# A change to a kernel

A Trainium2 kernel in Tile for eight cores. Each change is traced through the code before it is run; then its result is given, and at the end why.

## The inputs

From the reference program:

~~~python
kernel_name = 'mk_macaron_d1_jaxref_r4_767e16'
_drawn_inputs = setup_float32
def setup_float32(seed: int=0):
    np.random.seed(seed)
    _w = jnp.asarray
    def _L0_attn_setup():
        import jax, jax.numpy as jnp
        import numpy as np
        EMBED = 256
        HEADS = 16
        key = jax.random.key(0)
        ks = jax.random.split(key, 6)
        N, S = (1, 1024)
        half = EMBED // 2
        x = jax.random.normal(ks[0], (N, S, EMBED), dtype=jnp.float32)
        Wq = jax.random.normal(ks[1], (half, half), dtype=jnp.float32) * 0.02
        Wk = jax.random.normal(ks[2], (half, half), dtype=jnp.float32) * 0.02
        Wv = jax.random.normal(ks[3], (half, half), dtype=jnp.float32) * 0.02
        Wo = jax.random.normal(ks[4], (EMBED, half), dtype=jnp.float32) * 0.02
        bo = jnp.zeros((EMBED,), dtype=jnp.float32)
        return {'x': x, 'Wq': Wq, 'Wk': Wk, 'Wv': Wv, 'Wo': Wo, 'bo': bo}
    _L0_attn_in = _L0_attn_setup()
    def _L0_ffn_setup():
        import jax, jax.numpy as jnp
        import numpy as np
        B, N, D = (4, 512, 256)
        SPARSITY = 0.01
        key = jax.random.key(0)
        k1, k2, k3 = jax.random.split(key, 3)
        x = jax.random.normal(k1, (B, N, D), dtype=jnp.float32)
        spatial = jax.random.normal(k2, (D, D), dtype=jnp.float32) * 0.02
        freq = jnp.fft.fft(spatial, axis=-1)
        k = int(D * SPARSITY)
        mag = jnp.abs(freq)
        kth = jax.lax.top_k(mag, k)[0][:, -1:]
        w_sparse = jnp.where(mag >= kth, freq, 0.0 + 0j)
        bias = jax.random.normal(k3, (D,), dtype=jnp.float32) * 0.01
        return {'x': x, 'w_freq_real': jnp.real(w_sparse).astype(jnp.float32), 'w_freq_imag': jnp.imag(w_sparse).astype(jnp.float32), 'bias': bias}
    _L0_ffn_in = _L0_ffn_setup()
    _d = {'L0_attn_x': _L0_attn_in['x'], 'L0_attn_Wq': _L0_attn_in['Wq'], 'L0_attn_Wk': _L0_attn_in['Wk'], 'L0_attn_Wv': _L0_attn_in['Wv'], 'L0_attn_Wo': _L0_attn_in['Wo'], 'L0_attn_bo': _L0_attn_in['bo'], 'L0_ffn_w_freq_real': _L0_ffn_in['w_freq_real'], 'L0_ffn_w_freq_imag': _L0_ffn_in['w_freq_imag'], 'L0_ffn_bias': _L0_ffn_in['bias']}
    _x0 = _d['L0_attn_x']
    _d['L0_attn_x'] = jax.random.normal(jax.random.fold_in(jax.random.key(0), 1), (8, 512, 256), dtype=_x0.dtype)
    del _x0
    return _d
def setup_float32(seed=0):
    import zlib
    import numpy as np
    out = dict(_drawn_inputs(seed))
    spreads = {'L0_attn_bo': (0.0, 0.1)}
    factors = {'L0_attn_Wq': 8.0,
     'L0_attn_Wk': 8.0,
     'L0_attn_Wv': 8.0,
     'L0_attn_Wo': 8.0,
     'L0_ffn_bias': 6.884}
    for name, (base, spread) in spreads.items():
        noise = np.random.default_rng([zlib.crc32(name.encode()), seed]).standard_normal(out[name].shape)
        drawn = base * np.exp(spread * noise) if base else spread * noise
        out[name] = jnp.asarray(drawn.astype(out[name].dtype))
    for name, factor in factors.items():
        out[name] = (out[name] * factor).astype(out[name].dtype)
    return out
def setup_inputs():
    return {k: jnp.asarray(v).astype(jnp.bfloat16) for k, v in setup_float32(0).items()}
~~~

## The kernel

This version passes the check below. Lines that stand in the diff are not repeated here, as marked.

~~~python
import numpy as np
import ml_dtypes
import concourse.bass as bass
import concourse.tile as tile
from concourse import mybir
BF = mybir.dt.bfloat16
F32 = mybir.dt.float32
ALU = mybir.AluOpType
ACTF = mybir.ActivationFunctionType
PSUM = bass.MemoryType.PSUM
S, D, HD = 512, 256, 128
EPS = 1e-5
BANK = 2048
SAFE_LO, SAFE_HI = 2.0**-90, 2.0**90
def input_shard_spec():
    return {"L0_attn_x": (("core_a", "core_b", "hbm"), None, None)}
def _dft_table():
    n = np.arange(256)
    th = 2.0 * np.pi * ((n[:128, None] * n[None, :]) % 256) / 256.0
    c, s = np.cos(th), np.sin(th)
    cz = c.copy()
    cz[0] = 0.0
    (ce, co), (se, so), (ze, zo) = ((m[:, 0::2], m[:, 1::2]) for m in (c, s, cz))
    return np.concatenate([ce, se, -ce, co, so, -co, -so, ze, zo], axis=1).astype(ml_dtypes.bfloat16)
def _small_table():
    p = np.arange(128)
    diags = [np.diag(((p % 32) // 8 == j).astype(np.float64)) for j in range(4)]
    rows = np.zeros((128, 256))
    rows[0, :] = 0.5
    rows[1, 128:] = 1.0
    first = np.zeros((128, 256))
    first[0, :] = 1.0
    return np.concatenate([np.eye(128), rows, first] + diags, axis=1).astype(ml_dtypes.bfloat16)
def kernel(tc, ins, outs):
    nc = tc.nc
    x_in, out = ins["L0_attn_x"], outs[0]
    dft = nc.inline_tensor(_dft_table(), "dft_table")
    small = nc.inline_tensor(_small_table(), "small_table")
    head_rows = nc.inline_tensor(np.repeat(np.eye(16), 8, axis=0).astype(np.float32), "head_rows")
    groups = [list(range(8))]
    ET = mybir.EngineType
    with (
        tc.sbuf_pool(name="const", bufs=1) as cp,
        tc.sbuf_pool(name="work", bufs=1) as wp,
        tc.sbuf_pool(name="ptiles", bufs=12) as pp,
        tc.sbuf_pool(name="tail", bufs=2) as tp,
        tc.sbuf_pool(name="exact", bufs=1) as xp,
        tc.tile_pool(name="psum", bufs=1, space=PSUM) as ps,
        tc.manual_schedule(engines={ET.PE, ET.Activation, ET.DVE, ET.Pool}),
    ):
        def bank(name, b, shape, dtype=F32):
            return ps.tile(shape, dtype, name=name, offset=b * BANK)
        nc.scalar.preload_act_table_set("natural_log_exp_and_others")
        cs = cp.tile([128, 9, 128], BF, name="cs")
        w = [cp.tile([128, 2, D], BF, name=f"w{i}") for i in range(2)]
        xs = [cp.tile([128, 2, D], BF, name=f"xs{h}") for h in range(2)]
# ... lines 57 to 84 stand in the diff
        bias_b = cp.tile([128, D], BF, name="bias_b")
        nc.sync.dma_start(out=bias_b[:], in_=ins["L0_ffn_bias"][None, :].to_broadcast((128, D)))
        ident = sm[:, 0:128]
        selectors = (sm[:, 128:256], sm[:, 256:384])
        first_row = sm[:, 384:640]
# ... lines 90 to 96 stand in the diff
        nc.vector.memset(off[:], 0.0)
        nc.vector.memset(ones[:], 1.0)
        mean = cp.tile([128, 128], BF, name="mean")
        nc.vector.memset(mean[:], 1.0 / 256)
        bo_f = cp.tile([128, 2], F32, name="bo_f")
        nc.gpsimd.tensor_copy(out=bo_f[:], in_=bo_c[:])
        rowc = cp.tile([128, D], BF, name="rowc")
# ... lines 104 to 110 stand in the diff
        mm_w = [wp.tile([128, D], BF, name=f"mm_w{i}") for i in range(2)]
        womat = wp.tile([128, 2 * D], BF, name="womat")
        wqm = wp.tile([128, 512], BF, name="wqm")
        wkvt = wp.tile([128, 2, HD], BF, name="wkvt")
        mmc = [wp.tile([128, D], BF, name=f"mmc{i}") for i in range(2)]
        fold = [[wp.tile([128, D], BF, name=f"fold{i}{e}") for e in range(2)] for i in range(2)]
# ... lines 117 to 122 stand in the diff
        x1ct = wp.tile([128, 2, S], BF, name="x1ct")
        z2t = [wp.tile([128, n], BF, name=f"z2t_{i}") for i, n in enumerate((128, 128, 256))]
        kt_s = [wp.tile([128, n], BF, name=f"kt_{i}") for i, n in enumerate((128, 128, 256))]
        qm = [wp.tile([128, 4, 128], BF, name=f"qm{b}") for b in range(4)]
        mv1 = [wp.tile([128, 2, 2], F32, name=f"mv1_{h}") for h in range(2)]
        rs1 = [wp.tile([128, 2], F32, name=f"rs1_{h}") for h in range(2)]
        def z2t_of(t):
            return z2t[t][:] if t < 2 else z2t[2][:, (t - 2) * 128 : (t - 1) * 128]
        def k_of(t):
            return kt_s[t][:] if t < 2 else kt_s[2][:, (t - 2) * 128 : (t - 1) * 128]
        def rstd(dst, var, on_act=True):
            if on_act:
                nc.scalar.activation(dst, var, ACTF.Ln, bias=eps_t[0 : dst.shape[0], :])
# ... lines 136 to 142 stand in the diff
            return lambda: nc.vector.bn_aggr(out=dst, in_=st[:])
        def xhat(t):
            h, n = divmod(t, 2)
            nc.vector.tensor_scalar(
                out=z1[t][:], in0=xs[h][:, n, :], scalar1=mv1[h][:, n, 0:1], scalar2=rs1[h][:, n : n + 1],
                op0=ALU.subtract, op1=ALU.mult,
            )
        def mm(out_, lhsT, rhs, start, stop, **kw):
            nc.tensor.matmul(out_, lhsT=lhsT, rhs=rhs, start=start, stop=stop, skip_group_check=True, **kw)
        wps = bank("wps", 7, [128, 512])
# ... lines 153 to 158 stand in the diff
        nc.scalar.activation(rowc[0:1, :], rows[0:1, :], ACTF.Identity, bias=negm[:])
        pa = [bank(f"pa{i}", i, [128, 2, 256]) for i in range(2)]
        for e in range(2):
            for ot in range(2):
                mm(pa[ot][:, e, :], fold[0][e][:, ot * 128 : ot * 128 + 128], cs[:, 3 * e : 3 * e + 2, :], e == 0, False)
        for ot in range(2):
            for e in range(2):
                mm(
# ... lines 167 to 181 stand in the diff
                out=xc[t][:], in0=xs[h][:, n, :], scalar1=mv1[h][:, n, 0:1], scalar2=1.0, op0=ALU.subtract, op1=ALU.mult
            )
        xcentred(0)
        xcentred(1)
        natural = [
            (at[ot][:].rearrange("p (c m t) -> p t c m", c=2, t=2), pa[ot][:].rearrange("p t (c m) -> p t c m", c=2))
# ... lines 188 to 204 stand in the diff
            mm(dst, selectors[with_bo][:, 0:qn], rows[:], False, False)
        def x1_main(t, dst, stop, q0=0, qn=128):
            h, n = divmod(t, 2)
            for dt in range(2):
                mm(dst, z1t[h][:, dt, n * 128 + q0 : n * 128 + q0 + qn], mm_w[dt][:], False, stop and dt == 1)
        def heat(n, b, name):
            ph = bank(name, b, [128, 512])
# ... lines 212 to 222 stand in the diff
            for jt in range(2):
# ... lines 224 to 241 stand in the diff
                dst = xt[h][:, dt, n * 128 : n * 128 + 128]
                mm(dst, xc[t][:, dt * 128 : dt * 128 + 128], ident, n == 0 and dt == 0, False)
                mm(dst, rowc[:, dt * 128 : dt * 128 + 128], selectors[0], False, False)
        def xt_main(h, c0, cn):
            for dt in range(2):
                for kt in range(2):
                    mm(
                        xt[h][:, dt, c0 : c0 + cn], mmc[kt][:, dt * 128 : dt * 128 + 128],
                        z1t[h][:, kt, c0 : c0 + cn], False, kt == 1,
                    )
        def square(i, src):
            nc.scalar.activation(sq[i][:], src, ACTF.Square)
        def variance(i, b):
            pv = bank(f"pvar{i}", b, [128, rsb[i].shape[1]])
            for dt in range(2):
                mm(pv[:], mean[:], sq[i][:, dt, :], dt == 0, dt == 1)
# ... lines 258 to 278 stand in the diff
            for j in range(2):
                jj = 2 * i + j
# ... lines 281 to 301 stand in the diff
            if u >= len(units):
                return
            b, kts, ip = units[u]
            q0, qn = blocks[b]
            e = bank(f"e{u}", 2 * slots[u], [128, 2, 512])
            for n, kt in enumerate(kts):
                for a in range(2):
                    rsl = slice(32 * (2 * ip + a), 32 * (2 * ip + a) + 32)
                    mm(
                        e[:, a, n * 4 * qn : (n + 1) * 4 * qn].rearrange("p (j q) -> p j q", j=4), k_of(kt)[rsl, :],
                        qm[q0 // 128][rsl, :, q0 % 128 : q0 % 128 + qn], n == 0, True,
                    )
            p = pp.tile([128, 2, 512], BF, name="p", tag="p")
            pieces = len(kts) if u == len(units) - 1 else 1
            for c in range(pieces):
                csl = slice(c * 512 // pieces, (c + 1) * 512 // pieces)
                nc.scalar.activation(p[:, :, csl], e[:, :, csl], ACTF.Exp, scale=0.25)
            pts[u] = p
# ... lines 320 to 326 stand in the diff
                for a in range(2):
                    for j in range(4):
# ... lines 329 to 376 stand in the diff
                mm(pwm[:, et * 128 : et * 128 + 128], wo[:, et, :], ident, et == 0, True)
            for et in range(2):
# ... lines 379 to 387 stand in the diff
            nc.vector.tensor_tensor(
                out=att[0:qn], in0=o9[:, :, 0:8], in1=rd[0:qn, :].unsqueeze(2).to_broadcast((qn, 16, 8)), op=ALU.mult
            )
            inside = tp.tile([128, 16], F32, name="inside", tag="inside")
            nc.gpsimd.tensor_scalar(
                out=inside[0:qn, :], in0=rd[0:qn, :], scalar1=SAFE_LO, scalar2=SAFE_HI, op0=ALU.max, op1=ALU.min
            )
            nc.gpsimd.tensor_tensor(out=off[0:qn, b, :], in0=rd[0:qn, :], in1=inside[0:qn, :], op=ALU.subtract)
            return att
        def att_t(b, att, bk):
            qn = blocks[b][1]
            pat = bank(f"pat{b}", bk, [128, 128], BF)
            nc.tensor.transpose(pat[:, 0:qn], att[0:qn].rearrange("p h e -> p (h e)"), ident[0:qn, 0:qn])
            atts = tp.tile([128, 128], BF, name="atts", tag="atts")
            nc.vector.tensor_copy(out=atts[:, 0:qn], in_=pat[:, 0:qn])
            return atts
        pxs = {}
        def finish_pre(b, bk):
            q0, qn = blocks[b]
            t, o = divmod(q0, 128)
            if b == last:
                px = [bank(f"px{b}_{i}", bk + i, [128, D])[0:qn, :] for i in range(2)]
            else:
                both = bank(f"px{b}", bk, [128, 2, D])
                px = [both[0:qn, i, :] for i in range(2)]
            x1_pre(t, px[0], True, True, o, qn)
            x1_main(t, px[0], False, o, qn)
            for dt in range(2):
                mm(px[1], x1ct[:, dt, q0 : q0 + qn], mm_w[dt][:], b == last and dt == 0, False)
            pxs[b] = px
        def finish_a(b, atts):
            qn = blocks[b][1]
            px = pxs[b]
            for i in range(2):
                mm(px[i], atts[:, 0:qn], womat[:, i * D : (i + 1) * D], False, True)
            st3 = tp.tile([128, 6], F32, name="st3", tag="st3")
            mv3 = tp.tile([128, 2], F32, name="mv3", tag="mv3")
            rs3 = tp.tile([128, 1], F32, name="rs3", tag="rs3")
            x2h = tp.tile([128, D], F32, name="x2h", tag="x2h")
            nc.vector.bn_stats(out=st3[0:qn, :], in_=px[0])
            nc.vector.bn_aggr(out=mv3[0:qn, :], in_=st3[0:qn, :])
            rstd(rs3[0:qn, :], mv3[0:qn, 1:2], b == last)
            nc.vector.tensor_add(out=x2h[0:qn, :], in0=px[0], in1=hb[0:qn, :])
            return b, rs3, x2h
        def exchange(src, dst, repeat="R p f -> S p R f"):
            with tc.collective(replica_groups=groups, shared_outs=[dst[:]], sems=1) as cc:
                (recv,) = cc.sems
                inc = cc.remote_dma_broadcast_einops(dst[:], src[:], remote_sem=recv, repeat=repeat)
                cc.wait_inc(recv, inc, acquire=[dst[:]])
        evs = [wp.tile([qn, 8, D + 2 * (b == last)], BF, name=f"ev{b}") for b, (_, qn) in enumerate(blocks)]
        def finish_b(b, rs3, x2h):
            q0, qn = blocks[b]
            px = pxs.pop(b)
            w = D + 2 * (b == last)
            ob = wp.tile([qn, w], BF, name=f"ob{b}")
            if b == last:
                pf = bank("pf", 3, [128, 80])
                junk = wp.tile([qn, 80], BF, name="junk")
                mm(pf[0:qn, :], ones[:, 0:qn], off[:].rearrange("p b h -> p (b h)"), True, True)
                nc.scalar.activation(
                    junk[:], pf[0:qn, :], ACTF.Identity, accum_out=ob[:, D:w].bitcast(F32)
                )
            nc.vector.scalar_tensor_tensor(
                out=ob[:, 0:D], in0=px[1], scalar=rs3[0:qn, :], in1=x2h[0:qn, :], op0=ALU.mult, op1=ALU.add
            )
            ev = evs[b]
            inc = cc.remote_dma_broadcast_einops(ev[:], ob[:], remote_sem=cc.sems[b], repeat="R p f -> S p R f")
            cc.wait_inc(cc.sems[b], inc, acquire=[ev[:]])
            nc.sync.dma_start(out=out[:, q0 : q0 + qn, :].rearrange("r p d -> p r d"), in_=ev[:, :, 0:D])
        def exact():
            hm = xp.tile([128, 16], F32, name="hm")
            xob = xp.tile([128, 4, D], BF, name="xob")
            xev = xp.tile([128, 8, 4, D], BF, name="xev")
            nc.sync.dma_start(out=hm[:], in_=head_rows[:, :])
            qa = xp.tile([128, 4, 128], BF, name="qa")
            ka = xp.tile([128, S], BF, name="ka")
            vx = xp.tile([128, 4, HD], BF, name="vx")
            acc = xp.tile([128, 4, 128], F32, name="acc")
            qh = xp.tile([128, 4, 128], BF, name="qh")
            for i, (k0, kn) in enumerate(((0, 128), (128, 128), (256, 256))):
                nc.scalar.copy(out=ka[:, k0 : k0 + kn], in_=kt_s[i][:])
            nc.gpsimd.memset(acc[:], 0.0)
            for i in range(2):
                nc.gpsimd.tensor_copy(
                    out=vx[:, 2 * i : 2 * i + 2, :].rearrange("p t (h e) -> p t h e", e=8), in_=va[i][:, :, :, 0:8]
                )
            for b in range(4):
                nc.gpsimd.tensor_tensor(out=qa[:, b, :], in0=qm[b][:, 0, :], in1=qm[b][:, 1, :], op=ALU.add)
                for j in (2, 3):
                    nc.gpsimd.tensor_tensor(out=qa[:, b, :], in0=qa[:, b, :], in1=qm[b][:, j, :], op=ALU.add)
            with tc.For_i(0, 16) as h:
                rows_h = hm[:, bass.ds(h, 1)]
                nc.vector.tensor_scalar(out=qh[:], in0=qa[:], scalar1=rows_h, scalar2=None, op0=ALU.mult)
                for b in range(4):
                    e = bank(f"xe{b}", b % 2, [128, S])
                    mm(e[:], qh[:, b, :], ka[:], True, True)
                    top = xp.tile([128, 1], F32, name=f"top{b}")
                    den = xp.tile([128, 1], F32, name=f"den{b}")
                    pe = xp.tile([128, S], F32, name=f"pe{b}")
                    pn = xp.tile([128, S], BF, name=f"pn{b}")
                    pnt = xp.tile([128, 4, 128], BF, name=f"pnt{b}")
                    nc.vector.tensor_reduce(out=top[:], in_=e[:], op=ALU.max, axis=mybir.AxisListType.X)
                    nc.vector.tensor_scalar(out=top[:], in0=top[:], scalar1=-0.25, scalar2=None, op0=ALU.mult)
                    nc.scalar.activation(pe[:], e[:], ACTF.Exp, bias=top[:], scale=0.25, accum_out=den[:])
                    nc.vector.reciprocal(out=den[:], in_=den[:])
                    nc.vector.tensor_scalar(out=pn[:], in0=pe[:], scalar1=den[:], scalar2=None, op0=ALU.mult)
                    pt_ = bank(f"xt{b}", 2 + b % 2, [128, 4, 128], BF)
                    for kt in range(4):
                        nc.tensor.transpose(pt_[:, kt, :], pn[:, kt * 128 : kt * 128 + 128], ident)
                    nc.vector.tensor_copy(out=pnt[:], in_=pt_[:])
                    po = bank(f"xo{b}", 4 + b % 2, [128, 128])
                    for kt in range(4):
                        mm(po[:], vx[:, kt, :], pnt[:, kt, :], kt == 0, kt == 3)
                    nc.vector.scalar_tensor_tensor(
                        out=acc[:, b, :], in0=po[:], scalar=rows_h, in1=acc[:, b, :], op0=ALU.mult, op1=ALU.add
                    )
            for b in range(4):
                att = xp.tile([128, 128], BF, name=f"xatt{b}")
                nc.vector.tensor_copy(out=att[:], in_=acc[:, b, :])
                px = bank(f"xpx{b}", 7, [128, 2, D])
                x1_pre(b, px[:, 0, :], True, True)
                x1_main(b, px[:, 0, :], False)
                for dt in range(2):
                    mm(px[:, 1, :], x1ct[:, dt, b * 128 : b * 128 + 128], mm_w[dt][:], False, False)
                for i in range(2):
                    mm(px[:, i, :], att[:], womat[:, i * D : (i + 1) * D], False, True)
                st = xp.tile([128, 6], F32, name=f"xst{b}")
                mv = xp.tile([128, 2], F32, name=f"xmv{b}")
                rs = xp.tile([128, 1], F32, name=f"xrs{b}")
                x2h = xp.tile([128, D], F32, name=f"xx2h{b}")
                nc.vector.bn_stats(out=st[:], in_=px[:, 0, :])
                nc.vector.bn_aggr(out=mv[:], in_=st[:])
                rstd(rs[:], mv[:, 1:2])
                nc.vector.tensor_add(out=x2h[:], in0=px[:, 0, :], in1=hb[:])
                nc.vector.scalar_tensor_tensor(
                    out=xob[:, b, :], in0=px[:, 1, :], scalar=rs[:], in1=x2h[:], op0=ALU.mult, op1=ALU.add
                )
            exchange(xob, xev, "R p b f -> S p R b f")
            for b in range(4):
                nc.sync.dma_start(
# ... lines 528 to 541 stand in the diff
                    emit_e(u + 4)
                if u == 31:
                    emit_av(u, od, [0])
                    half[3] = finish_a(3, atts[3])
                    emit_av(u, od, [1])
                    att[4] = norm(4, od)
# ... lines 548 to 558 stand in the diff
                        finish_pre(c, 7)
                        if c < 3:
                            half[c] = finish_a(c, atts[c])
                    if u == t2 and c < 3:
                        finish_b(*half[c])
                if u == 30:
                    finish_pre(4, 0)
            atts[4] = att_t(4, att[4], 2)
            finish_b(*finish_a(4, atts[4]))
        flag = wp.tile([1, 1], F32, name="flag")
        nc.vector.tensor_reduce(
            out=flag[:], in_=evs[last][0:1, :, D : D + 2].bitcast(F32), op=ALU.add, axis=mybir.AxisListType.XY
        )
        unsafe = nc.values_load(
            flag[:].bitcast(mybir.dt.int32), skip_runtime_bounds_check_because="only compared with zero"
        )
        with tc.If(unsafe != 0, preferred_fallthrough_block=False):
            exact()
~~~

## The check

Each version is built for the chip and then run in the instruction-level simulator with its race detector on. The run must end, and the outputs must be finite and agree with the reference within bounds. A version can fail by a data race, a semaphore race, a deadlock, NaN or inf, wrong values, a read of memory that it has not written, or a refusal by the build. The simulator fills memory that was never written with NaN and refuses most reads of bytes that still belong to an earlier tile. Tile gives a tile its slot at its first write; tiles of one tag take their slots in the order in which the code first writes them, while other ready work may be reordered; a deadlock over slots is found when the kernel is built.

## Change 1, to the kernel above

~~~diff
--- before.py
+++ after.py
@@ -57,28 +57,26 @@
         sm = cp.tile([128, 1152], BF, name="sm")
         rows = cp.tile([128, D], BF, name="rows")
         warm = cp.tile([128, 512], BF, name="warm")
-        for i in range(2):
-            nc.vector.memset(w[i][0:1, 0, :], 0.0)
+        nc.vector.memset(warm[:], 0.0)
         nc.vector.memset(rows[:], 0.0)
-        nc.vector.memset(warm[:], 0.0)
         xv = x_in[0].rearrange("(t p) d -> p t d", p=128)
         dfv = dft.rearrange("p (b c) -> p b c", c=128)
         for i, (eng, name) in enumerate([(nc.sync, "L0_ffn_w_freq_real"), (nc.scalar, "L0_ffn_w_freq_imag")]):
-            eng.dma_start(out=w[i][1:128, 0, :], in_=ins[name][1:128, :])
+            eng.dma_start(out=w[i][:, 0, :], in_=ins[name][0:128, :])
             eng.dma_start(out=w[i][:, 1, :], in_=ins[name][128:256, :])
         nc.sync.dma_start(out=cs[:, 0:3, :], in_=dfv[:, 0:3, :])
         nc.scalar.dma_start(out=cs[:, 3:7, :], in_=dfv[:, 3:7, :])
         nc.sync.dma_start(out=xs[0][:], in_=xv[:, 0:2, :])
+        nc.scalar.dma_start(out=cs[:, 7:9, :], in_=dfv[:, 7:9, :])
+        nc.sync.dma_start(out=sm[:, 0:640], in_=small[:, 0:640])
         nc.scalar.dma_start(out=xs[1][:], in_=xv[:, 2:4, :])
-        nc.sync.dma_start(out=sm[:, 0:640], in_=small[:, 0:640])
-        nc.sync.dma_start(out=cs[:, 7:9, :], in_=dfv[:, 7:9, :])
         nc.gpsimd.dma_start(out=rows[0:1, :], in_=ins["L0_ffn_bias"][None, :])
         nc.gpsimd.dma_start(out=rows[1:2, :], in_=ins["L0_attn_bo"][None, :])
-        bo_c = cp.tile([128, 2], BF, name="bo_c")
-        nc.gpsimd.dma_start(out=bo_c[:], in_=ins["L0_attn_bo"].rearrange("(t p) -> p t", p=128))
         wqkv = cp.tile([128, 3, HD], BF, name="wqkv")
         for i, n in enumerate(["L0_attn_Wq", "L0_attn_Wk", "L0_attn_Wv"]):
             nc.gpsimd.dma_start(out=wqkv[:, i, :], in_=ins[n][:, :])
+        bo_c = cp.tile([128, 2], BF, name="bo_c")
+        nc.gpsimd.dma_start(out=bo_c[:], in_=ins["L0_attn_bo"].rearrange("(t p) -> p t", p=128))
         nc.sync.dma_start(out=sm[:, 640:1152], in_=small[:, 640:1152])
         wo = cp.tile([128, 2, HD], BF, name="wo")
         nc.sync.dma_start(out=wo[:], in_=ins["L0_attn_Wo"].rearrange("(t p) h -> p t h", p=128))
@@ -90,7 +88,7 @@
         diags = sm[:, 640:1152]
         eps_t = cp.tile([128, 1], F32, name="eps_t")
         nc.vector.memset(eps_t[:], EPS)
-        nhalf = cp.tile([128, 1], F32, name="nhalf")
+        nhalf = cp.tile([128, 2], F32, name="nhalf")
         nc.vector.memset(nhalf[:], -0.5)
         off = cp.tile([128, 5, 16], BF, name="off")
         ones = cp.tile([128, 64], BF, name="ones")
@@ -104,7 +102,7 @@
         nc.vector.memset(rowc[:], 0.0)
         va = [cp.tile([128, 2, 16, 9], BF, name=f"va{i}") for i in range(2)]
         for i in range(2):
-            nc.vector.memset(va[i][:], 1.0)
+            nc.gpsimd.memset(va[i][:], 1.0)
         hb = cp.tile([128, D], F32, name="hb")
         z1 = [wp.tile([128, D], BF, name=f"z1_{t}") for t in range(4)]
         z1t = [wp.tile([128, 2, 256], BF, name=f"z1t{h}") for h in range(2)]
@@ -117,6 +115,12 @@
         xc = [wp.tile([128, D], BF, name=f"xc{t}") for t in range(4)]
         sq = [wp.tile([128, 2, 128], BF, name=f"sq{t}") for t in range(2)] + [wp.tile([128, 2, 256], BF, name="sq2")]
         rsb = [wp.tile([128, n], F32, name=f"rsb{i}") for i, n in enumerate((128, 128, 256))]
+        xtb = [wp.tile([128, 2, 256], BF, name=f"xtb{h}") for h in range(2)]
+        ones_f = cp.tile([128, 128], F32, name="ones_f")
+        nc.gpsimd.memset(ones_f[:], 1.0)
+        ve2 = wp.tile([128, 2], F32, name="ve2")
+        rs2 = wp.tile([128, 2], F32, name="rs2")
+        diag2 = [wp.tile([128, 128], F32, name=f"diag2{n}") for n in range(2)]
         negm = wp.tile([1, 1], F32, name="negm")
         junk0 = wp.tile([1, D], BF, name="junk0")
         at = [wp.tile([128, 512], BF, name=f"at{i}") for i in range(2)]
@@ -136,7 +140,7 @@
                 nc.scalar.activation(dst, dst, ACTF.Exp, scale=-0.5)
             else:
                 nc.gpsimd.tensor_scalar(out=dst, in0=var, scalar1=EPS, scalar2=1.0, op0=ALU.add, op1=ALU.mult)
-                nc.gpsimd.tensor_tensor(out=dst, in0=dst, in1=nhalf[0 : dst.shape[0], :], op=ALU.pow)
+                nc.gpsimd.tensor_tensor(out=dst, in0=dst, in1=nhalf[0 : dst.shape[0], 0 : dst.shape[1]], op=ALU.pow)
         def stats(dst, src, name):
             st = wp.tile([128, 6], F32, name=name)
             nc.vector.bn_stats(out=st[:], in_=src)
@@ -153,6 +157,7 @@
         for _ in range(5):
             mm(wps[:], warm[:, 0:128], warm[:], True, True)
         for i in range(2):
+            nc.vector.memset(w[i][0:1, 0, :], 0.0)
             for e, op in enumerate((ALU.add, ALU.subtract)):
                 nc.vector.tensor_tensor(out=fold[i][e][:], in0=w[i][:, 0, :], in1=w[i][:, 1, :], op=op)
         nc.scalar.activation(junk0[:], rows[0:1, :], ACTF.Copy, scale=-1.0 / 256, accum_out=negm[:])
@@ -167,15 +172,9 @@
                     pa[ot][:, e, :], fold[1][e][:, ot * 128 : ot * 128 + 128], cs[:, 3 * e + 1 : 3 * e + 3, :],
                     False, True,
                 )
-        pwq = bank("pwq", 2, [128, 512])
-        mm(pwq[:], wqkv[:, 0, :], diags, True, True)
-        pw = bank("pw", 7, [128, 256], BF)
-        for i in range(2):
-            nc.tensor.transpose(pw[:, i * 128 : i * 128 + 128], wqkv[:, 1 + i, :], ident)
         ag = [stats(mv1[0][:, n, :], xs[0][:, n, :], f"st1_{n}") for n in range(2)]
         ag[0]()
         ag[1]()
-        rstd(rs1[0][:], mv1[0][:, :, 1])
         def xcentred(t):
             h, n = divmod(t, 2)
             nc.gpsimd.tensor_scalar(
@@ -188,17 +187,10 @@
             for ot in range(2)
         ]
         nc.scalar.copy(out=natural[0][0], in_=natural[0][1])
-        nc.scalar.copy(out=wqm[:], in_=pwq[:])
-        ag2 = stats(mv1[1][:, 0, :], xs[1][:, 0, :], "st1_2")
+        rstd(rs1[0][:], mv1[0][:, :, 1])
         nc.vector.tensor_copy(out=natural[1][0], in_=natural[1][1])
         xhat(0)
         xhat(1)
-        nc.vector.tensor_copy(out=wkvt[:], in_=pw[:].rearrange("p (a b) -> p a b", a=2))
-        ag3 = stats(mv1[1][:, 1, :], xs[1][:, 1, :], "st1_3")
-        ag2()
-        ag3()
-        xcentred(2)
-        xcentred(3)
         def x1_pre(t, dst, with_bo, start, q0=0, qn=128):
             h, n = divmod(t, 2)
             mm(dst, ident[:, q0 : q0 + qn], xs[h][:, n, :], start, False)
@@ -212,11 +204,14 @@
             for _ in range(n):
                 mm(ph[:], warm[:, 0:128], warm[:], True, True)
         def z1_transpose(h):
-            pt = bank(f"pt{h}", 3, [128, 4, 128], BF)
+            pt = bank(f"pt{h}", 7 if h else 3, [128, 4, 128], BF)
             for n in range(2):
                 for dt in range(2):
                     nc.tensor.transpose(pt[:, 2 * dt + n, :], z1[2 * h + n][:, dt * 128 : dt * 128 + 128], ident)
-            return z1t[h][:], pt[:].rearrange("p (d n) f -> p d (n f)", d=2)
+            return [
+                (z1t[h][:, :, n * 128 : n * 128 + 128], pt[:].rearrange("p (d n) f -> p n d f", d=2)[:, n])
+                for n in range(2)
+            ]
         pm = [bank(f"pm{i}", 4 + i, [128, D]) for i in range(2)]
         rhs2 = {(0, 0): cs[:, 7:9, :], (0, 1): cs[:, 1:5:3, :], (1, 0): cs[:, 0:6:5, :], (1, 1): cs[:, 1:7:5, :]}
         for n, (ot, ri) in enumerate([(0, 0), (0, 1), (1, 0), (1, 1)]):
@@ -224,18 +219,26 @@
                 lo = ri * 256 + jt * 128
                 mm(pm[jt][:], at[ot][:, lo : lo + 128], rhs2[ot, ri], n == 0, n == 3)
             if n == 1:
-                o_, i_ = z1_transpose(0)
-                nc.scalar.copy(out=o_, in_=i_)
-        def m_evac(dst):
-            for jt, eng in ((0, nc.scalar), (1, nc.vector)):
+                z1c = z1_transpose(0)
+        def m_evac(dst, both=True):
+            for jt in range(2):
                 o_ = dst[jt][:].rearrange("p (m t) -> p t m", t=2)
                 i_ = pm[jt][:].rearrange("p (t m) -> p t m", t=2)
-                if jt == 0:
+                if jt == 0 and both:
                     nc.scalar.mul(out=o_, in_=i_, mul=0.5 / 256)
                 else:
                     nc.vector.tensor_scalar(out=o_, in0=i_, scalar1=0.5 / 256, scalar2=None, op0=ALU.mult)
         m_evac(mmc)
-        xt = [bank(f"xt{h}", 6 + h, [128, 2, 256]) for h in range(2)]
+        nc.scalar.copy(out=z1c[0][0], in_=z1c[0][1])
+        nc.vector.tensor_copy(out=z1c[1][0], in_=z1c[1][1])
+        pwq = bank("pwq", 2, [128, 512])
+        mm(pwq[:], wqkv[:, 0, :], diags, True, True)
+        pw = bank("pw", 7, [128, 256], BF)
+        for i in range(2):
+            nc.tensor.transpose(pw[:, i * 128 : i * 128 + 128], wqkv[:, 1 + i, :], ident)
+        nc.vector.tensor_copy(out=wqm[:], in_=pwq[:])
+        nc.vector.tensor_copy(out=wkvt[:], in_=pw[:].rearrange("p (a b) -> p a b", a=2))
+        xt = [bank("xt0", 6, [128, 2, 256])]
         def xt_pre(t):
             h, n = divmod(t, 2)
             for dt in range(2):
@@ -258,21 +261,22 @@
             rstd(rsb[i][:], pv[:])
         def z2_of(i, src):
             nc.vector.tensor_tensor(out=z2t[i][:], in0=src, in1=rsb[i][:], op=ALU.mult)
-        rstd(rs1[1][:], mv1[1][:, :, 1])
-        xhat(2)
-        xhat(3)
+        ag = [stats(mv1[1][:, n, :], xs[1][:, n, :], f"st1_{n + 2}") for n in range(2)]
+        ag[0]()
+        ag[1]()
+        rstd(rs1[1][:], mv1[1][:, :, 1], False)
+        xcentred(2)
+        xcentred(3)
         xt_pre(0)
-        xt_pre(1)
         xt_main(0, 0, 128)
         square(0, xt[0][:, :, 0:128])
         for jt in range(2):
             mm(pm[jt][:], at[0][:, jt * 128 : jt * 128 + 128], first_row, False, True)
-        variance(0, 1)
+        variance(0, 0)
+        z2_of(0, xt[0][:, 0, 0:128])
+        xt_pre(1)
         xt_main(0, 128, 128)
-        o_, i_ = z1_transpose(1)
         square(1, xt[0][:, :, 128:256])
-        z2_of(0, xt[0][:, 0, 0:128])
-        nc.scalar.copy(out=o_, in_=i_)
         pq = [bank(f"pq0_{i}", 1 + i, [128, 2, 128]) for i in range(2)]
         pk = bank("pk0", 0, [128, 128])
         for i in range(2):
@@ -281,21 +285,17 @@
                 mm(pq[i][:, j, :], wqm[:, jj * 128 : jj * 128 + 128], z2t[0][:], j == 0, True)
             if i == 0:
                 mm(pk[:], wkvt[:, 0, :], z2t[0][:], True, True)
-        variance(1, 3)
-        for t in (2, 3):
-            xt_pre(t)
-        xt_main(1, 0, 256)
         nc.vector.tensor_copy(out=qm[0][:, 0:2, :], in_=pq[0][:])
         nc.scalar.copy(out=qm[0][:, 2:4, :], in_=pq[1][:])
         nc.vector.tensor_copy(out=kt_s[0][:], in_=pk[:])
-        square(2, xt[1][:])
-        m_evac(mm_w)
+        variance(1, 3)
+        m_evac(mm_w, False)
         z2_of(1, xt[0][:, 0, 128:256])
         blocks = [(0, 128), (128, 128), (256, 128), (384, 64), (448, 64)]
         units = []
-        for b, (q0, qn) in enumerate(blocks):
-            kn = 128 // qn
-            units += [(b, list(range(k, k + kn)), ip) for k in range(0, 4, kn) for ip in range(2)]
+        for b, tiles in [(0, (0, 1)), (1, (0, 1)), (0, (2, 3)), (1, (2, 3)), (2, (0, 1, 2, 3)), (3, (0, 2)), (4, (0, 2))]:
+            kn = 128 // blocks[b][1]
+            units += [(b, list(range(k, k + kn)), ip) for k in tiles for ip in range(2)]
         slots = [0, 1, 0, 1] + [(2, 0, 1)[i % 3] for i in range(len(units))]
         pts = {}
         def emit_e(u):
@@ -320,7 +320,7 @@
         def emit_av(u, od, pieces=None):
             b, kts, ip = units[u]
             qn = blocks[b][1]
-            first = u == 0 or units[u - 1][0] != b
+            first = u in (0, 16, 24, 28)
             for n, kt in enumerate(kts):
                 if pieces is not None and n not in pieces:
                     continue
@@ -329,48 +329,74 @@
                         h = 4 * (2 * ip + a) + j
                         lo = (n * 4 + j) * qn
                         mm(
-                            od[0:qn, 9 * h : 9 * h + 9], pts[u][:, a, lo : lo + qn], va[kt // 2][:, kt % 2, h, :],
+                            (od[:, b] if b < 2 else od)[0:qn, 9 * h : 9 * h + 9], pts[u][:, a, lo : lo + qn], va[kt // 2][:, kt % 2, h, :],
                             first and n == 0 and a == 0 and j == 0, True,
                         )
         emit_e(0)
         emit_e(1)
-        variance(2, 5)
         pk = bank("pk1", 4, [128, 128])
         mm(pk[:], wkvt[:, 0, :], z2t[1][:], True, True)
         nc.vector.tensor_copy(out=kt_s[1][:], in_=pk[:])
-        z2_of(2, xt[1][:, 0, :])
         emit_e(2)
-        def x1ct_of(h):
+        def values(i, b):
+            pv = bank(f"pv{i}", b, [128, 2, HD])
+            for t in range(2):
+                mm(pv[:, t, :], z2t_of(2 * i + t), wkvt[:, 1, :], t == 0, True)
+            nc.vector.tensor_copy(out=va[i][:, :, :, 0:8], in_=pv[:].rearrange("p t (h e) -> p t h e", e=8))
+        def keep(h):
+            nc.vector.tensor_copy(out=xtb[h][:], in_=xt[h][:])
+        def with_bo(h):
             for dt in range(2):
-                nc.vector.tensor_scalar(
-                    out=x1ct[:, dt, h * 256 : h * 256 + 256], in0=xt[h][:, dt, :], scalar1=bo_f[:, dt : dt + 1],
-                    scalar2=None, op0=ALU.add,
-                )
-        od = bank("od0", 6, [128, 512])
-        def busy(od, n, start=False, qn=128):
-            for _ in range(n):
-                mm(od[0:qn, 256:512], warm[:, 0:qn], warm[:, 0:256], start, True)
-        pk = bank("pk23", 5, [128, 256])
-        mm(pk[:], wkvt[:, 0, :], z2t[2][:], True, True)
-        nc.vector.tensor_copy(out=kt_s[2][:], in_=pk[:])
-        emit_e(3)
-        x1ct_of(1)
-        x1ct_of(0)
-        def values(b):
-            pv = bank("pv", b, [128, 4, HD])
-            for t in range(4):
-                mm(pv[:, t, :], z2t_of(t), wkvt[:, 1, :], t == 0, True)
-            for i in range(2):
-                nc.vector.tensor_copy(
-                    out=va[i][:, :, :, 0:8], in_=pv[:, 2 * i : 2 * i + 2, :].rearrange("p t (h e) -> p t h e", e=8)
+                nc.gpsimd.tensor_scalar(
+                    out=x1ct[:, dt, h * 256 : h * 256 + 256], in0=xtb[h][:, dt, :], scalar1=bo_f[:, dt : dt + 1],
+                    scalar2=1.0, op0=ALU.add, op1=ALU.mult,
                 )
         def queries(b, bk):
             pq_ = bank(f"pq{b}", bk, [128, 4, 128])
             for j in range(4):
                 mm(pq_[:, j, :], wqm[:, j * 128 : j * 128 + 128], z2t_of(b), j == 0, True)
             nc.vector.tensor_copy(out=qm[b][:], in_=pq_[:])
+        queries(1, 5)
+        emit_e(3)
+        keep(0)
+        values(0, 7)
         emit_e(4)
-        values(7)
+        od = bank("od01", 6, [128, 2, 256])
+        xhat(2)
+        xhat(3)
+        def second_half_1():
+            for o_, i_ in z1_transpose(1):
+                nc.vector.tensor_copy(out=o_, in_=i_)
+        def second_half_2():
+            xt.append(bank("xt1", 7, [128, 2, 256]))
+            xt_pre(2)
+            xt_pre(3)
+            xt_main(1, 0, 256)
+            keep(1)
+            nc.vector.tensor_tensor(out=sq[2][:], in0=xtb[1][:], in1=xtb[1][:], op=ALU.mult)
+        def second_half_3():
+            pv = bank("pvar2", 7, [128, 2])
+            for n in range(2):
+                for dt in range(2):
+                    mm(
+                        pv[:, n : n + 1], sq[2][:, dt, n * 128 : n * 128 + 128], mean[:, 0:1],
+                        n == 0 and dt == 0, dt == 1,
+                    )
+            nc.vector.tensor_scalar(out=ve2[:], in0=pv[:], scalar1=EPS, scalar2=None, op0=ALU.add)
+            nc.gpsimd.tensor_tensor(out=rs2[:], in0=ve2[:], in1=nhalf[:], op=ALU.pow)
+            for n in range(2):
+                nc.vector.tensor_scalar(
+                    out=diag2[n][:], in0=ident, scalar1=rs2[:, n : n + 1], scalar2=None, op0=ALU.mult
+                )
+        def second_half_4():
+            prs = bank("prs", 7, [128, 256])
+            for n in range(2):
+                mm(prs[:, n * 128 : n * 128 + 128], ones_f[:], diag2[n][:], n == 0, True)
+            nc.vector.tensor_tensor(out=z2t[2][:], in0=xtb[1][:, 0, :], in1=prs[:], op=ALU.mult)
+        def second_half_5():
+            pk = bank("pk23", 7, [128, 256])
+            mm(pk[:], wkvt[:, 0, :], z2t[2][:], True, True)
+            nc.vector.tensor_copy(out=kt_s[2][:], in_=pk[:])
         def wo_m():
             pwm = bank("pwm", 7, [128, 2 * D])
             for et in range(2):
@@ -379,9 +405,11 @@
                 mm(pwm[:, D:], wo[:, et, :], mm_w[et][:], False, et == 1)
             nc.vector.tensor_copy(out=womat[:], in_=pwm[:])
         last = len(blocks) - 1
+        def of_block(od, b):
+            return od[:, b, 0:144] if b < 2 else od[:, 0:144]
         def norm(b, od):
             qn = blocks[b][1]
-            o9 = od[0:qn, 0:144].rearrange("p (h e) -> p h e", e=9)
+            o9 = of_block(od, b)[0:qn].rearrange("p (h e) -> p h e", e=9)
             rd = tp.tile([128, 16], F32, name="rd", tag="rd")
             nc.vector.reciprocal(out=rd[0:qn, :], in_=o9[:, :, 8])
             att = tp.tile([128, 16, 8], BF, name="att", tag="att")
@@ -528,14 +556,20 @@
                     out=out[:, b * 128 : b * 128 + 128, :].rearrange("r p d -> p r d"), in_=xev[:, :, b, :]
                 )
         steps = {
-            1: lambda: queries(1, 7), 3: wo_m, 5: lambda: queries(2, 7), 14: lambda: queries(3, 7),
+            0: [second_half_1], 1: [second_half_2, lambda: with_bo(0)], 2: [second_half_3], 3: [second_half_4, second_half_5],
+            5: [
+                lambda: nc.gpsimd.tensor_scalar(
+                    out=hb[:], in0=bias_b[:], scalar1=0.5, scalar2=0.0, op0=ALU.mult, op1=ALU.add
+                )
+            ],
+            6: [lambda: values(1, 7), lambda: with_bo(1)], 8: [lambda: queries(2, 7)], 10: [wo_m],
+            16: [lambda: queries(3, 7)],
         }
-        nc.gpsimd.tensor_scalar(out=hb[:], in0=bias_b[:], scalar1=0.5, scalar2=0.0, op0=ALU.mult, op1=ALU.add)
         att, atts, half = {}, {}, {}
         with tc.collective(replica_groups=groups, shared_outs=[ev[:] for ev in evs], sems=len(evs)) as cc:
             for u in range(32):
                 b = units[u][0]
-                if u and units[u - 1][0] != b:
+                if u in (16, 24, 28):
                     od = bank(f"od{b}", 6, [128, 512])
                 if u % 2 == 0 and u >= 2:
                     emit_e(u + 3)
@@ -548,11 +582,11 @@
                     finish_b(*half[3])
                     break
                 emit_av(u, od)
-                if u in steps:
-                    steps[u]()
-                if u in (7, 15, 23, 27):
+                for step in steps.get(u, ()):
+                    step()
+                if u in (11, 15, 23, 27):
                     att[b] = norm(b, od)
-                for c, (t0, t1, t2) in enumerate(((9, 11, 13), (17, 18, 20), (24, 25, 27), (28, 30, 0))):
+                for c, (t0, t1, t2) in enumerate(((12, 13, 15), (17, 18, 20), (24, 25, 27), (28, 30, 0))):
                     if u == t0:
                         atts[c] = att_t(c, att[c], 7)
                     if u == t1:
~~~

### Trace

1. The hunks in order.
   - Loads: the row 0 memset of `w[i]` moves. `w[i][:, 0, :]` is now loaded whole. Some DMAs are reordered or change queue.
   - `nhalf` becomes [128,2], and the `va` memset moves to Pool.
   - New SBUF tiles: `xtb`, `ones_f`, `ve2`, `rs2`, `diag2`.
   - `rstd` slices `nhalf` by column.
   - The memset of `w` row 0 now stands before `fold`.
   - `pwq` (bank 2) and `pw` (bank 7) come after `m_evac(mmc)`. The statistics of half 1 come later.
   - `z1_transpose` returns two copies per half, in bank 3 or 7. `m_evac` gains `both`.
   - Only `xt0` (bank 6) exists early. `variance(0, 0)` replaces bank 1. `xt_pre(1)` comes later.
   - Units are reordered; `first` is `u in (0, 16, 24, 28)`; `od01` is [128,2,256] in bank 6.
   - Half 1 is done in `second_half_1` to `second_half_5`, all in bank 7. `values` is split, `with_bo` and `keep` are new, and `busy` is gone.
   - `of_block`, `steps`, and the trips of `norm` and of the tail change.

2. Loads. Does the memset of row 0 meet the DMA of the same row? The DMA of `w[i][:, 0, :]` is traced first and `nc.vector.memset(w[i][0:1, 0, :], 0.0)` later. That is a write after write, which Tile orders, and `fold` follows on DVE with the same tile tracked. `rows` is still memset before its two DMAs. `cs[:, 7:9]` is first read by `rhs2[0,0]`, after its DMA.

3. `rstd(rs1[1][:], mv1[1][:, :, 1], False)`: `dst` is [128,2], `var` is [128,2] with a step, and `nhalf[0:128, 0:2]` is filled by its memset. All are SBUF, which Pool may use. For `rs3` the slice is [qn,1]. The shapes agree.

4. Setup banks. `wps` in 7 has no later access, so `pw` may take 7. `pwq` takes 2, first used there. `wqm` and `wkvt` are copied on DVE before `pq0_*`, `pk0`. `pt0` sits in bank 3 and is read by ACT (`z1c[0]`) and DVE (`z1c[1]`). Could these two reads collide in one bank? The Trainium skill's PSUM page says even read with read collides; Tile serializes accesses of two engines to one bank of one tensor, so they do not overlap. The view `"p (d n) f -> p n d f"` indexed `[:, n]` is [128,2,128], as is `z1t[h][:, :, n*128:...]`; slot `2*dt+n` agrees with it.

5. `xt0`. `xt_pre(0)` starts with `n == 0 and dt == 0`, which clears the bits of the whole bank. `xt_main(0, 0, 128)` adds to columns 0:128 of both `dt`. Then `square(0)`, `variance(0, 0)` and `z2_of(0)` read. `xt_pre(1)` writes columns 128:256 without start. Would it add to stale data? Those columns' bits were cleared by the first start and nothing wrote them since, so the first write overwrites and the rest add. `pvar0` takes bank 0 after `natural[0]` read `pa0`, and `pk0` takes bank 0 after `rstd(rsb[0])`. `pvar1` in 3 follows the `z1c` reads.

6. Units. The list gives u0-3 = block 0 with tiles 0,1; u4-7 = block 1 with 0,1; u8-11 = block 0 with 2,3; u12-15 = block 1 with 2,3; u16-23 block 2; u24-27 block 3; u28-31 block 4. The count is 32, as the loop has.
   - Slots: e0 in banks 0,1; e1 in 2,3; e2 and e3 the same again; e4 in 4,5; e5 slot 0; e6 slot 1; e7 slot 2.
   - e0 follows the reads of `pk0` and `pq0_0`; e1 follows those of `pq0_1` and `pvar1`.
   - `pk1` (bank 4) and `pq1` (bank 5) follow `m_evac(mm_w, False)`, and both are copied out before e4.
   - e4 reads `qm[1]`, written by `queries(1, 5)`, which stands before `emit_e(3)`.

7. Does any `emit_e` come before its operands? Trip u=2 emits 5,6; u=4 emits 7,8; u=12 emits 15,16; u=20 emits 23,24. Unit 8 reads `k_of(2)`, that is `kt_s[2]`, written by `second_half_5` at u=3. Unit 16 reads `qm[2]`, written at u=8. Unit 24 reads `qm[3]`, written at u=16. `va[1]` is first read in AV at u=8, and `values(1, 7)` runs at u=6. Each is written first. At most about five `p` tiles are live out of 12.

8. `od01`. At u=0 the first matmul has start True and clears bank 6; `xt0` was last read by `keep(0)` and the DVE products, all traced before. Block 1 at u=4 writes `od[:, 1]` without start: bits clear, so it overwrites. Block 0 resumes at u=8 without start and adds. Block 1 resumes at u=12. A second start in this bank would have destroyed block 0's sums, as the PSUM page of the Trainium skill states for two open groups, but `first` is true next only at 16, when a fresh `od2` is made. `norm(0)` at u=11 reads `od[:, 0]`; u=12 writes `od[:, 1]` in the same bank from PE. Tile serializes that pair in the one tensor. `norm(1)` at u=15 precedes `od2`. `of_block` gives [128,144] in both forms.

9. Bank 7 in program order: `pv0`, then `pt1` (u=0), `xt1` (u=1), `pvar2` (u=2), `prs` and `pk23` (u=3), `pv1` (u=6), `pq2` (8), `pwm` (10), `pat0` (12), `px0` (13, last read in `finish_b` at 15), `pq3` (16), `pat1` (17), `px1` (18 to 20), `pat2` (24), `px2` (25 to 27), `pat3` (28), `px3` (30, 31). Is a tile read after the next one's first write? `xt1` is read only by `keep(1)`, because `sq[2]`, `z2t[2]` and `with_bo(1)` read `xtb[1]`. No tile overlaps the next, so no wait cycle arises here.

10. `second_half_3`. `pvar2[:, n]` = sum over d of `sq[2][d, q] * mean[d, 0]`: lhsT [128,128], rhs [128,1], out [128,1]. The start is at n=0, dt=0 only; column 1 has a clear bit and is overwritten, then dt=1 adds. `ve2` is copied out with EPS on DVE, and Pool's `pow` reads only SBUF `ve2` and `nhalf`, so no Pool access to PSUM. `diag2[n]` is `ident` scaled by the f32 column `rs2`.

11. `second_half_4`. Both operands are F32; out[m, q] = sum of 1 times `diag2` = rs2[q], 128 columns for each n, 256 f32 in one bank. `z2t[2]` then takes one PSUM input and one SBUF input, within the one-PSUM-input limit. `mean` holds 1/256 over 256 channels, so the scale equals that of the removed `variance(2, 5)`. The bf16 `xtb` adds one rounding, the size of those already present.

12. Cross-engine order. DVE's `diag2` waits for Pool's `pow`, which waits for DVE's earlier `ve2`. Pool before it holds `with_bo(0)`, waiting for the earlier `keep(0)`. `xhat(2)` on DVE waits for Pool's `rs1[1]`, which needs only earlier DVE statistics. No engine waits for work behind itself. `xcentred(2)` and `xcentred(3)` precede `xt_pre(2)` and `xt_pre(3)` by far.

13. Names and late readers. `with_bo` as a function does not meet the parameter of `x1_pre`, which is local. `xt.append` precedes the use of `xt[1]`. `busy` has no caller among the loop's printed lines. `hb` is written at u=5 and read at u=13. `x1ct` for half 0 is written at u=1 and for half 1 at u=6; block 2 reads it at u=25. `womat` is written at u=10 and read at 13. `exact()` reads `kt_s`, `va`, `qm`, `x1ct`, all complete by the end.

14. Tail and semaphores. `finish_b` keeps one `cc.sems[b]` per block; trips 15, 20, 27, 31 and the end use 0 to 4 in order. `px4` takes banks 0,1 at u=30 after e29's exponent; `pat4` takes 2 and `pf` 3 after e30's. No semaphore is shared anew. SBUF growth is a few KiB, so no sum is needed.

15. Weighing: no fault was found. The riskiest new access is block 1's start-less accumulation in `od01` beside block 0's open sums; it is closed by `first = u in (0, 16, 24, 28)`. Next is the chain of reuse in bank 7, closed by `keep(1)`. The forecast is a pass, with some doubt left for the f32 matmul and the extra roundings.

Verdict before the run: it passes the check (chance of passing: 86 in 100).

### Result

The version passed the check.

## Why change 1 passed

A near version deadlocked:

~~~text
concourse.bass_interp.DeadlockException: Deadlock detected!
Tile pq3_676 (needed by I-677, InstMatmult from kernel.py::155) is waiting for a slot of tag 'offset=14336 bytes=2048 bufs=1 align_bytes=32' of pool 'psum' (bufs=1); all of that tag's slots are held by px0_632.
If the tiles on a line above must be live at the same time, raise bufs= for their tag or give some of them another tag.
If tiles on the same bytes must be live at the same time, give one of them other bytes, for example with offset= or a larger ring window.
Core 0, ins I-678, InstMatmult from kernel.py::155 deadlocked waiting for instruction I-677, InstMatmult from kernel.py::155 to start in instruction I-678
[cut]
~~~

From that version to this one:

~~~diff
--- before.py
+++ after.py
@@ -558,6 +558,11 @@
         steps = {
             0: [second_half_1], 1: [second_half_2, lambda: with_bo(0)], 2: [second_half_3], 3: [second_half_4, second_half_5],
+            5: [
+                lambda: nc.gpsimd.tensor_scalar(
+                    out=hb[:], in0=bias_b[:], scalar1=0.5, scalar2=0.0, op0=ALU.mult, op1=ALU.add
+                )
+            ],
             6: [lambda: values(1, 7), lambda: with_bo(1)], 8: [lambda: queries(2, 7)], 10: [wo_m],
-            15: [lambda: queries(3, 7)],
+            16: [lambda: queries(3, 7)],
         }
         att, atts, half = {}, {}, {}
~~~

The riskiest place is PSUM bank 7, where `pq3` follows `px0`. In each trip before u=31 the code runs `for step in steps.get(u, ()):` before the loop that calls `finish_b`. For block 0 the trips are `(12, 13, 15)`: `finish_pre(0, 7)` writes `px0` at u=13, and its last reader is `in0=px[1]` in `finish_b` at u=15, after that trip's steps.

The near version held `15: [lambda: queries(3, 7)]`. There `pq3` was first written in code order before the last read of `px0`. The message names exactly this: `pq3_676` waits for offset 14336, which is 7 × 2048, with `bufs=1`, and "all of that tag's slots are held by px0_632". The matmul needed the slot, while the reader that would free it stood later in the code. This order, with one slot and with `tc.manual_schedule` holding DVE's instructions in the order of the code, is the rule that decides; it comes from the code and the message.

`16: [lambda: queries(3, 7)]` puts the write one trip after `finish_b(0)`, and before `pat1` at u=17. It still stands before `emit_e(24)` at u=20, the first reader of `qm[3]`. No step falls between u=18 and u=20 or u=25 and u=27, where `px1` and `px2` are open. The added `hb` line at u=5 precedes the read in `finish_a` at u=13; the message does not concern it.

The trace in hindsight. The forecast was right. Step 9 decided it: it lists `px0` as "last read in `finish_b` at 15" and then `pq3` at 16, the order that the near version broke. It did not say that steps run before `finish_b` within a trip, which makes 15 too early and 16 safe.

Step 4's claim that `wps` has no later access holds: every line marked as left out stands in the diff, and only the `for _ in range(5):` matmuls touch `wps`. The pass settles for the simulator the two doubts of step 15, the f32 matmul and the extra roundings; no run on a chip is shown.

To carry over. When a step that takes a single-slot PSUM bank is moved to another trip of an unrolled loop, compare its place inside that trip, as well as the trip number, with the last reader of the bank's previous tile.
